# A change to a kernel

A Trainium2 kernel in raw Bass. Each change is traced through the code before it is run; then its result is given, and at the end why.

## The inputs

From the reference program:

~~~python
kernel_name = 'mk_gnn_resnorm_d2_gnn_r32_75f28a'
~~~

The reference program's inputs, by name, type and shape:

~~~text
x: float32 [3125, 128]
src: int32 [100000]
dst: int32 [100000]
edge_type_16: int32 [100000]
edge_weight: float32 [100000]
L0_gnn_W: float32 [128, 128]
L0_gnn_b: float32 [128]
L0_gnn_gamma: float32 [128]
L0_gnn_beta: float32 [128]
L1_gnn_W_rel: float32 [3, 16, 128, 128]
L1_gnn_b_rel: float32 [3, 128]
L1_gnn_W_loop: float32 [3, 128, 128]
L1_gnn_W_gat: float32 [3, 128, 128]
L1_gnn_attn_l: float32 [3, 4, 32]
L1_gnn_attn_r: float32 [3, 4, 32]
L1_gnn_b_gat: float32 [3, 128]
L1_gnn_W_fuse: float32 [256, 128]
L1_gnn_b_fuse: float32 [128]
L1_gnn_W_gate: float32 [129, 128]
L1_gnn_b_gate: float32 [128]
~~~

## The kernel

This version passes the check below. Parts that the changes do not touch are left out, as marked.

~~~python
import numpy as np
import concourse.bass as bass
from concourse import mybir
from contextlib import ExitStack
F32 = mybir.dt.float32
I32 = mybir.dt.int32
BF16 = mybir.dt.bfloat16
F16 = mybir.dt.float16
ALU = mybir.AluOpType
ACT = mybir.ActivationFunctionType
AX = mybir.AxisListType.X
D = 128
N = 3125
E = 100000
R = 16
H = 4
DH = D // H
L = 3
P = 125
TILES = E // P
KT = 4
PASSES = TILES // KT
NP = 5
TS = NP * KT
RING = (0, 1, 2, 0, 1)
SUPERS = PASSES // NP
W = 20
RC = R * W
HC = H * W
CH = 500
CHUNKS = -(-N // CH)
NPAD = CHUNKS * CH
CT = CH // P
CH2 = CT * D
PARTS = 3
SPLIT = D + H
ROW = SPLIT + PARTS * D // 2
SLOTS = TS // CT
LOOPED = (CHUNKS - 1) // 2 * 2
ER_EARLY = 2
LOOPED_ROWS = SLOTS // 2 * 2
SR = 100
SC = E // SR
SK = SC // P
HK = SK // 2
NR = -(-N // W)
FAR = 1.0e30
NONE = -1.0e28
WIDE = 60.0
WEIGHT_LOADS = 13 + 2 * L
EMPTY = 1.0e-37
OUT_PARTS = ((0, 8), (8, 16), (16, N // P))
EPS = 1e-5
SLOPE = 0.2
def spread(ap, dim, n):
    ap = ap.unsqueeze(dim)
    shape = list(ap.shape)
    shape[dim] = n
    return ap.broadcast_to(shape)
def chunks(engine, looped):
    with engine.Fori(0, looped // 2) as two:
        for b in range(2):
            yield engine.snap(two * 2 + b), CT, b
    for c in range(looped, CHUNKS):
        yield c, min(CT, N // P - c * CT), c % 2
def build(nc, x, src, dst, etype, eweight, w0, b0, gamma, beta, wrel, brel, wloop, wgat,
          attnl, attnr, bgat, wfuse, bfuse, wgate, bgate, out, tables, x1_dram, most_dram):
    ctx = ExitStack()
    with ctx:
        def sb(name, shape, dt=F32):
            return ctx.enter_context(nc.sbuf_tensor(name, shape, dt))
        def psum(name, shape):
            return ctx.enter_context(nc.psum_tensor(name, shape, F32))
        def sem(name):
            return ctx.enter_context(nc.semaphore(name))
        ident = sb("ident", [128, 128])
        ones = sb("ones", [128, 128])
        mean_w = sb("mean_w", [128, 128])
        iota = sb("iota", [128, 160])
        pidx_i = sb("pidx_i", [128, 1], I32)
        pidx = sb("pidx", [128, 1])
        eps = sb("eps", [128, 1])
        wrel_sb = sb("wrel_sb", [128, R, D])
        wloop_sb = sb("wloop_sb", [128, L, D])
        wgat_sb = sb("wgat_sb", [128, L, D])
        wfuse_sb = sb("wfuse_sb", [128, 2, D])
        wgate_sb = sb("wgate_sb", [128, D])
        w0t = sb("w0t", [128, D])
        cols = sb("cols", [128, 8 + 2 * L])
        GAMMA, BETA, BFUSE, BGATE, WTW, GB, TW = range(7)
        BREL, BGAT = 8, 8 + L
        centre = sb("centre", [128, 2, D])
        row_w = sb("row_w", [128, SPLIT])
        wl = sb("wl", [128, L, H])
        wr = sb("wr", [128, L, H])
        wr_b = sb("wr_b", [128, H, P])
        dst_t = sb("dst_t", [P, TILES])
        ety_t = sb("ety_t", [P, TILES])
        src_t = sb("src_t", [P, TILES + TS], I32)
        gmin0 = sb("gmin0", [P, PASSES])
        gbase = sb("gbase", [P, PASSES])
        base_i = sb("base_i", [P, SUPERS, 8], I32)
        rounds_f = sb("rounds_f", [P, 2])
        rounds_i = sb("rounds_i", [P, 1], I32)
        er_b = sb("er_b", [128, H, NPAD])
        acc = sb("acc", [128, 3, NPAD])
        h_t = sb("h_t", [128, NPAD])
        el_all = sb("el_all", [P, CHUNKS * CT, H])
        gmx = sb("gmx", [P, H])
        idx = sb("idx", [P, 2, TS], I32)
        rows = sb("rows", [P, TS, ROW])
        var = sb("var", [P, 3, CHUNKS * CT])
        rows_b = rows[:, :, :].bitcast(BF16)
        rel = sb("rel", [P, 3, KT, RC], BF16)
        wts = sb("wts", [P, 3, KT, HC])
        agg_flat = sb("agg_flat", [128, 5 * CH])
        agg = agg_flat[:, 0:NP * (RC + HC)].rearrange("p (a c) -> p a c", a=NP)
        part = sb("part", [128, 3, NP * W])
        ld = sb("ld", [P, TILES])
        iota16 = sb("iota16", [P, RC], F16)
        far = sb("far", [P, TS, W])
        relkey = sb("relkey", [P, TILES])
# ... lines 123 to 132 left out
        el_wide = small[:, 110:111].bitcast(I32)
        head_of, win_of = small[0:HC, 40:40 + H], small[0:HC, 50:50 + W]
        most_col, most_rhs = small[0:HC, 100:101], small[0:HC, 75:75 + W]
        most_el = acc[0:H, 0, :]
        iota_i = agg_flat[:, 0:RC].bitcast(I32)
        stage = [agg_flat[:, i * CH:(i + 1) * CH] for i in range(5)]
        staged = [sb("staged", [128, CH]), stage[0]]
        er_flat = er_b[:, :, :].rearrange("p a b -> p (a b)")
# ... lines 141 to 149 left out
        bank = [banks[:, i, :] for i in range(8)]
        pair = [banks[0:P, k:k + 2, :].rearrange("p b (t c) -> p (b t) c", c=512 // 2) for k in (4, 6)]
        s = {}
        def S(name):
            if name not in s:
                s[name] = sem(name)
            return s[name]
# ... lines 157 to 159 left out
        WRITES = (-(-CHUNKS // 2), CHUNKS // 2)
# ... lines 161 to 237 left out
        def _(pool):
            nc.gpsimd.iota(iota_i, [[1, RC]], base=0, channel_multiplier=0).then_inc(S("iotas"), 1)
            nc.gpsimd.iota(pidx_i[:, :], [[0, 1]], base=0, channel_multiplier=1).then_inc(S("iotas"), 1)
            nc.gpsimd.memset(ones[:, :], 1.0).then_inc(S("ones_set"), 1)
            nc.gpsimd.memset(mean_w[:, :], 1.0 / D).then_inc(S("ones_set"), 1)
            nc.gpsimd.memset(eps[:, :], EPS).then_inc(S("passes_done"), NP)
# ... lines 244 to 252 left out
            def restart(done):
                pool.nop(nofuse=True)
                pool.dma_reset(gather_sems)
                pool.sem_clear(gather_sems)
                pool.sem_inc(S(done), 1)
            for stage_no in range(L + 1):
# ... lines 259 to 307 left out
                def stage_features(c, tiles, b, n, source, ready, count):
                    pool.wait_ge(S(ready), count)
                    pool.wait_ge(S("rows_major"), n + 1)
                    pool.nop(nofuse=True)
                    nc.gpsimd.tensor_copy(staged[b][:, 0:tiles * P], source[:, bass.ds(c * CH, tiles * P)]
                                          ).then_inc(S("staged"), 1)
# ... lines 314 to 322 left out
                if stage_no < L:
                    nc.gpsimd.memset(acc[:, 0:2, :], 0.0)
                    nc.gpsimd.memset(acc[:, 2, :], EMPTY).then_inc(S("sums_cleared"), 1)
                    pool.wait_ge(S("rows_major"), k0 + CHUNKS + 2)
                    nc.gpsimd.memset(agg_flat[:, :], 0.0).then_inc(S("zeros_set"), 1)
        @block.tensor
        def _(pe):
            def mm(o, a, b, start=True, stop=True):
                return nc.tensor.matmul(o, a, b, start=start, stop=stop)
            pe.wait_ge(S("ident_set"), 1)
# ... lines 333 to 344 left out
            for k in range(4):
                t = mm(bank[2][0:P, k * SR:(k + 1) * SR], ones[0:SR, 0:P],
                       seq_f[2][:, k * SR:(k + 1) * SR])
            t.then_inc(S("spans_spread"), 1)
# ... lines 349 to 352 left out
            t.then_inc(S("loops_transposed"), 1)
            mm(bank[6][:, 0:L], wfuse_sb[:, 0, :], cols[:, BREL:BREL + L], True, False)
            mm(bank[6][:, 0:L], wfuse_sb[:, 1, :], cols[:, BGAT:BGAT + L], False, True).then_inc(S("biases_fused"), 1)
            pe.wait_ge(S("w0_scaled"), 1)
            mm(bank[3][:, D:2 * D], centre[:, 0, :], w0t[:, :]).then_inc(S("w0_folded"), 1)
            mm(bank[7][0:P, 0:D], stage[3][:, D:D + P], stage[4][:, 0:D]).then_inc(S("beta_row"), 1)
            pe.wait_ge(S("loops_kept"), 1)
            for l in range(L):
                m = mm(bank[0][:, l * D:(l + 1) * D], stage[2][:, l * D:(l + 1) * D], wfuse_sb[:, 0, :])
            m.then_inc(S("loops_fused"), 1)
            pe.wait_ge(S("weight_rows"), 1)
            mm(bank[4][:, 0:1], ones[0:SR, :], small[0:SR, 8:9]).then_inc(S("weight_total"), 1)
            pe.wait_ge(S("rounds_set"), 1)
            wide = pe.alloc_register("wide")
            rounds = pe.value_load(rounds_i[0:1, 0:1], min_val=1, max_val=NR)
            def rows_product(n, tiles, b, width, w):
                pe.wait_ge(S("staged"), n + 1)
                pe.wait_ge(S("pair_kept"), n + 1)
                for k in range(tiles):
                    t = mm(pair[b][:, k, 0:width], staged[b][:, k * P:(k + 1) * P], w)
                t.then_inc(S("rows_major"), 1)
            def spread_er(c, tiles, l):
                width = tiles * P + (W if tiles < CT else 0)
                for h in range(H):
                    pe.wait_ge(S("er_kept"), (c + l * CHUNKS) * H + (h + 1))
                    mm(bank[6 + h % 2][0:P, 0:width], wr_b[:, h, :], h_t[:, bass.ds(c * CH, width)]
                       ).then_inc(S("er_major"), 1)
            def project(stage_no, qa):
                pe.wait_ge(S("agg_kept"), qa * NP + 2 * stage_no)
                pe.wait_ge(S("part_ready"), qa + stage_no)
                for r in range(R):
                    mm(bank[4][:, 0:NP * W], wrel_sb[:, r, :], agg[:, :, r * W:(r + 1) * W],
                       r == 0, r == R - 1)
                for h in range(H):
                    m = mm(bank[5][h * DH:(h + 1) * DH, 0:NP * W],
                           wgat_sb[:, stage_no - 1, h * DH:(h + 1) * DH],
                           agg[:, :, RC + h * W:RC + (h + 1) * W])
                m.then_inc(S("projected"), 1)
            for stage_no in range(L + 1):
                if stage_no:
                    pe.wait_ge(wrel_loaded, 16 * stage_no)
                    l = stage_no - 1
                    pe.wait_ge(S("pair_kept"), (stage_no + 1) * CHUNKS + 2)
                    pe.nop(nofuse=True)
                    with pe.Fori(0, ER_EARLY) as c:
                        spread_er(c, CT, l)
                    pe.wait_ge(S("el_max"), stage_no)
                    nc.tensor.transpose(bank[5][0:2 * H, 0:P], small[0:P, 0:2 * H], ident[0:P, 0:P]
                                        ).then_inc(S("el_max_t"), 1)
                    pe.wait_ge(S("el_diag"), stage_no)
                    mm(bank[2][0:P, 0:2 * H], ones[0:2 * H, 0:P], small[0:2 * H, 20:20 + 2 * H]
                       ).then_inc(S("el_max_b"), 1)
                    l = stage_no - 1
                    with pe.Fori(ER_EARLY, CHUNKS - 1) as c:
                        spread_er(c, CT, l)
                    spread_er(CHUNKS - 1, N // P - (CHUNKS - 1) * CT, l)
                    pe.wait_ge(S("el_wide_set"), stage_no)
                    pe.nop(nofuse=True)
                    pe.load(wide, el_wide[0:1, :])
                    with pe.If_eq(wide, 1):
                        pe.wait_ge(S("er_kept"), CHUNKS * H * stage_no + 2)
                        with pe.Fori(0, rounds) as j:
                            with pe.Fori(0, PASSES) as g:
                                pe.wait_ge(S(f"most_cols{l}"), j * PASSES + (g + 2))
                                nc.tensor.transpose(bank[7][0:HC, 0:P], mwin_f[:, 0, :], ident[0:P, 0:P]
                                                    ).then_inc(S(f"most_turned{l}"), 1)
                                pe.wait_ge(S(f"most_spread{l}"), j * PASSES + (g + 1))
                                mm(bank[2][0:H, 0:W], head_of, most_rhs).then_inc(S(f"most_heads{l}"), 1)
                        pe.wait_ge(S(f"most_kept{l}"), rounds * PASSES)
                        pe.wait_ge(S(f"most_restarted{l}"), rounds + 1)
                        pe.nop(nofuse=True)
                    pe.wait_ge(S("zeros_set"), stage_no)
                    for k in (RING[3], RING[4], 3):
                        m = mm(bank[k][:, 0:RC + HC], ones[:, :], agg_flat[:, 0:RC + HC])
                    m.then_inc(S("banks_zeroed"), 1)
                with pe.Fori(0, rounds) as j:
                    pe.wait_ge(S("restarted"), j + (1 if stage_no == 0 else rounds * stage_no + 1))
                    pe.nop(nofuse=True)
                    with pe.Fori(0, SUPERS) as sp_no:
                        q = pe.snap((rounds * stage_no + j) * SUPERS + sp_no)
                        if stage_no == 0:
                            pe.wait_ge(S("hits_set"), q + 1)
                            pe.wait_ge(S("sum_kept"), q + 1)
                            for i in range(NP):
                                pe.wait_ge(gathered[i], (sp_no + 1) * (16 * KT))
                                for t in range(KT):
                                    m = mm(bank[0][:, i * W:(i + 1) * W], rows[:, i * KT + t, 0:D],
                                           far[:, i * KT + t, :], t == 0, t == KT - 1)
                                m.then_inc(S("passes_done"), 1)
                        else:
                            qa = pe.snap((rounds * (stage_no - 1) + j) * SUPERS + sp_no)
                            for i in range(NP):
                                pe.wait_ge(gathered[i], (sp_no + 1) * (16 * KT))
                                pe.wait_ge(S("onehots"), qa * NP + (i + 1))
                                pe.wait_ge(S("agg_kept"), qa * NP + (2 * (stage_no - 1) + (1, 2, 2, 3, 4)[i]))
                                for t in range(KT):
                                    for k in range(PARTS):
                                        c0 = 2 * SPLIT + k * D
                                        mm(bank[RING[i]][:, 0:RC], rows_b[:, i * KT + t, c0:c0 + D],
                                           rel[:, RING[i], t, :], t == 0 and k == 0, t == KT - 1 and k == PARTS - 1)
                                pe.wait_ge(S("weights_set"), qa * NP + (i + 2))
                                for t in range(KT):
                                    mm(bank[RING[i]][:, RC:RC + HC], rows[:, i * KT + t, 0:D],
                                       wts[:, RING[i], t, :], t == 0, t == KT - 1)
                                if i == 0:
                                    pe.wait_ge(S("den_kept"), qa + stage_no)
                                for t in range(KT):
                                    m = mm(bank[3][:, i * HC:(i + 1) * HC], ones[0:P, :],
                                           wts[:, RING[i], t, :], t == 0, t == KT - 1)
                                m.then_inc(S("passes_done"), 1)
                                if i == 0:
                                    project(stage_no, qa)
                if stage_no:
                    project(stage_no, pe.snap(rounds * (SUPERS * stage_no)))
                if stage_no == 0:
                    for c, tiles, b in chunks(pe, LOOPED):
                        rows_product(c, tiles, b, 2 * D, centre[:, :, :].rearrange("p a d -> p (a d)"))
                    for c in range(CHUNKS):
                        last = min((c + 1) * CT, N // P)
                        pe.wait_ge(S("x1_rows"), 1 + [last <= b for _, b in OUT_PARTS].index(True))
                        if c >= 2:
                            pe.wait_ge(S("h_set"), c - 1)
                        for k in range(c * CT, last):
                            t = nc.tensor.transpose(bank[c % 2][:, (k - c * CT) * P:(k - c * CT + 1) * P],
                                                    normed_rows[:, k, :], ident[0:P, 0:P])
                        t.then_inc(S("x1_turned"), 1)
                else:
                    l = stage_no - 1
                    pe.wait_ge(S("sums_ready"), stage_no + 1)
                    pe.nop(nofuse=True)
                    for c, tiles, b in chunks(pe, LOOPED):
                        n = c + l * CHUNKS
                        width = tiles * P
                        cc = bass.ds(c * CH, width)
                        pe.wait_ge(S("h_set"), n + CHUNKS)
                        mm(bank[1][:, 0:width], wfuse_sb[:, 0, :], acc[:, 0, cc], True, False)
                        mm(bank[1][:, 0:width], wloop_sb[:, l, :], h_t[:, cc], False, False)
                        pe.wait_ge(S("branches"), n + 1)
                        mm(bank[1][:, 0:width], wfuse_sb[:, 1, :], acc[:, 1, cc], False, True).then_inc(S("fused"), 1)
                    if l == 0:
                        for c, tiles, b in chunks(pe, LOOPED):
                            width = tiles * P
                            pe.wait_ge(S("gate_in"), c + 1)
                            pe.wait_ge(S("gate_set"), c + 1)
                            mm(bank[2][:, 0:width], wgate_sb[:, :], acc[:, 0, bass.ds(c * CH, width)]
                               ).then_inc(S("gated"), 1)
                for c, tiles, b in chunks(pe, LOOPED):
# ... lines 500 to 505 left out
        def _(dve):
            v = nc.vector
            def linker(name, base=0):
                n = [0]
                def link(ins):
                    n[0] += 1
                    ins.then_inc(S(name), 1)
                    dve.wait_ge(S(name), base + n[0])
                return link
# ... lines 515 to 534 left out
            for a in range(3):
                for half in range(2):
                    dve.wait_ge(S("edges_transposed"), 2 * a + half + 1)
                    o = dsts[a][:, 0:TILES].rearrange("p (t k) -> p k t", k=SK)[:, half * HK:(half + 1) * HK, :]
                    i_ = bank[half][0:P, 0:HK * SR].rearrange("p (k t) -> p k t", t=SR)
                    ins = v.tensor_scalar(o, i_, scale[a], None, ALU.mult)
                    ins.then_inc(S("edges_tiled"), 1)
            dve.wait_ge(S("edges_tiled"), 6)
            for k, c in enumerate((0, 1, 4, 5)):
# ... lines 544 to 546 left out
            for k in range(4):
                o = (gmin0[:, :], gspan)[k // 2].rearrange("p (t a) -> p a t", a=2)[:, k % 2, :]
                ins = v.tensor_copy(o, bank[2][0:P, k * SR:(k + 1) * SR])
            link(ins)
            link(v.tensor_reduce(rounds_f[:, 0:1], gspan, AX, ALU.max))
            link(v.tensor_scalar(base_f[:, 0:NR], iota[0:P, 0:NR], float(W), None, ALU.mult))
# ... lines 553 to 583 left out
            for i, o in enumerate((wl, wr)):
                link(v.tensor_tensor(attn_b[i], attn_b[i], wgat_sb[:, :, :].rearrange("p l d -> p (l d)"), ALU.mult))
                ins = v.tensor_reduce(o[:, :, :].rearrange("p l h -> p (l h)"),
                                      attn_b[i].rearrange("p (g j) -> p g j", j=DH), AX, ALU.add)
                link(ins)
            wide = dve.alloc_register("wide")
            rounds = dve.value_load(rounds_i[0:1, 0:1], min_val=1, max_val=NR)
# ... lines 591 to 593 left out
            def add_part(n3, addr, name, base, done):
                lk = linker(name, base)
                for i in range(NP):
                    a = acc[:, 0:n3, bass.ds(addr[i], W)]
                    ins = v.tensor_tensor(a, a, part[:, 0:n3, i * W:(i + 1) * W], ALU.add)
                    if i < NP - 1:
                        lk(ins)
                ins.then_inc(S(done), 1)
            cur = [dve.alloc_register(f"base{i}") for i in range(NP)]
            prev = [dve.alloc_register(f"prev{i}") for i in range(NP)]
            def values(regs):
                return [dve.snap(r_, min_val=0, max_val=N) for r_ in regs]
# ... lines 606 to 622 left out
            def end_round(name, j, keyed):
                nk = 7 if keyed else 3
                v.tensor_scalar(gbase[:, :], gbase[:, :], float(W), None, ALU.add).then_inc(S(name), 1)
                dve.wait_ge(S(name), j * (nk + 1) + (nk + 1))
                dve.nop(nofuse=True)
            def find_most(l):
                lk = linker(f"most_start{l}")
                lk(v.tensor_reduce(head_of, ident[0:HC, 0:HC].rearrange("p (h w) -> p h w", w=W), AX, ALU.add))
                lk(v.tensor_reduce(win_of, ident[0:HC, 0:HC].rearrange("p (h w) -> p w h", w=W), AX, ALU.add))
                v.memset(mwin_f[0:1, 0, 0:1], 0.0).then_inc(S(f"most_cols{l}"), 1)
                lk(v.memset(most_el, -FAR))
                lk(v.tensor_copy(gbase[:, :], gmin0[:, :]))
                with dve.Fori(0, rounds) as j:
                    start_round(f"most_round{l}", j, False)
                    with dve.Fori(0, SUPERS) as sp_no:
# ... lines 638 to 646 left out
                        for i in range(NP):
# ... lines 648 to 653 left out
                            dve.wait_ge(S(f"most_turned{l}"), n + 1)
                            lk(v.tensor_reduce(most_col, bank[7][0:HC, 0:P], AX, ALU.max))
                            v.tensor_scalar(most_rhs, win_of, most_col, None, ALU.mult
                                            ).then_inc(S(f"most_spread{l}"), 1)
# ... lines 658 to 669 left out
            def sweep(stage_no, exact):
# ... lines 671 to 673 left out
                with dve.Fori(0, rounds) as j:
# ... lines 675 to 682 left out
                    with dve.Fori(0, SUPERS) as sp_no:
                        q = dve.snap((rounds * stage_no + j) * SUPERS + sp_no)
                        ql = dve.snap(j * SUPERS + sp_no)
                        dve.load(cur, base_i[0:1, bass.ds(sp_no, 1), 0:NP])
                        bases = values(cur)
                        ld_s = spread(ld[:, bass.ds(sp_no * TS, TS)], 2, W)
                        cols_w = spread(iota[0:P, 0:W], 1, TS)
                        if stage_no == 0:
                            dve.wait_ge(S("passes_done"), (q + 1) * NP)
                            v.tensor_tensor(far[:, :, :], cols_w, ld_s, ALU.is_equal
                                            ).then_inc(S("hits_set"), 1)
                            dve.wait_ge(S("sum_ready"), q + 1)
                            add_part(1, bases, "added0", ql * (NP - 1), "sum_kept")
                        else:
                            qa = dve.snap((rounds * l + j) * SUPERS + sp_no)
                            lk = linker("far_steps", qa * 2)
                            lk(v.tensor_tensor(far[:, :, :], cols_w, ld_s, ALU.not_equal))
                            lk(v.tensor_scalar(far[:, :, :], far[:, :, :], -FAR, None, ALU.mult))
                            for i in range(NP):
                                g0 = i * KT
                                lk = linker("score_steps", (qa * NP + i) * 3)
                                er_w = er_b[0:P, :, bass.ds(bases[i], W)]
                                dve.wait_ge(gathered[i], (sp_no + 1) * (16 * KT))
                                v.tensor_tensor(raw, spread(far[:, g0:g0 + KT, :], 2, H),
                                                spread(rows[:, g0:g0 + KT, D:D + H], 3, W), ALU.add)
                                most = mwin[:, 0, :, :] if exact else spread(gmx[:, :], 2, W)
                                if exact:
                                    dve.wait_ge(S(f"window_loaded{l}"), ((ql * NP) + (i + 1)) * 16)
                                lk(v.tensor_tensor(mwin[:, 0, :, :], er_w, most, ALU.add))
                                v.tensor_tensor(raw, raw, spread(er_w, 1, KT), ALU.add)
                                lk(v.scalar_tensor_tensor(out=mwin[:, 1, :, :], in0=mwin[:, 0, :, :], scalar=SLOPE,
                                                          in1=mwin[:, 0, :, :], op0=ALU.mult, op1=ALU.max))
                                if exact:
                                    v.memset(small[0:1, 131:132], 0.0).then_inc(S(f"window_used{l}"), 1)
                                dve.wait_ge(S("weights_set"), qa * NP + (i + 1))
                                lk(v.scalar_tensor_tensor(out=score_f, in0=raw_f, scalar=SLOPE, in1=raw_f,
                                                          op0=ALU.mult, op1=ALU.max))
                                v.tensor_tensor(score_f, score_f,
                                                spread(mwin[:, 1, :, :].rearrange("p h w -> p (h w)"), 1, KT),
                                                ALU.subtract).then_inc(S("scores_set"), 1)
                                dve.wait_ge(S("passes_done"), q * NP + (4, 5, 5, 6, 7)[i])
                                for t in range(KT):
                                    ins = v.tensor_scalar(rel[:, RING[i], t, :], iota16[:, :],
                                                          relkey[:, bass.ds(sp_no * TS + (g0 + t), 1)], None,
                                                          ALU.is_equal)
                                ins.then_inc(S("onehots"), 1)
                                if i == 2:
                                    addr = values(prev)
                                    dve.wait_ge(S("part_ready"), qa + (stage_no + 1))
                                    add_part(3, addr, "added", qa * (NP - 1), "part_kept")
                            for a, b in zip(prev, bases):
                                dve.reg_mov(a, b)
                    end_round("rounds_layer" if stage_no else "rounds_first", jl, stage_no > 0)
            for stage_no in range(L + 1):
                l = stage_no - 1
                if stage_no:
                    lk = linker("largest_el", (stage_no - 1) * 5)
                    dve.wait_ge(S("el_kept"), CHUNKS * stage_no)
                    els = el_all[:, 0:N // P, :].rearrange("p n h -> p h n")
                    v.tensor_reduce(small[0:P, 0:H], els, AX, ALU.max)
                    lk(v.tensor_reduce(small[0:P, 8:8 + H], els, AX, ALU.min))
                    v.tensor_scalar(small[0:P, H:2 * H], small[0:P, 8:8 + H], -1.0, None, ALU.mult
                                    ).then_inc(S("el_max"), 1)
                    dve.wait_ge(S("el_max_t"), stage_no)
                    lk(v.tensor_reduce(small[0:2 * H, 16:17], bank[5][0:2 * H, 0:P], AX, ALU.max))
                    v.tensor_scalar(small[0:2 * H, 20:20 + 2 * H], ident[0:2 * H, 0:2 * H], small[0:2 * H, 16:17],
                                    None, ALU.mult).then_inc(S("el_diag"), 1)
                    dve.wait_ge(S("el_max_b"), stage_no)
                    lk(v.tensor_copy(gmx[:, :], bank[2][0:P, 0:H]))
                    lk(v.tensor_tensor(small[0:P, 30:30 + H], gmx[:, :], bank[2][0:P, H:2 * H], ALU.add))
                    lk(v.tensor_reduce(small[0:P, 35:36], small[0:P, 30:30 + H], AX, ALU.max))
                    v.tensor_scalar(el_wide[0:P, :], small[0:P, 35:36], WIDE, None, ALU.is_gt
                                    ).then_inc(S("el_wide_set"), 1)
                    dve.wait_ge(S("sums_cleared"), stage_no)
                    dve.wait_ge(S("el_wide_set"), stage_no)
                    dve.nop(nofuse=True)
                    for r_ in prev:
                        dve.reg_mov(r_, 0)
                    dve.load(wide, el_wide[0:1, :])
                    with dve.If_eq(wide, 1):
                        find_most(l)
                if stage_no:
                    with dve.If_eq(wide, 1):
                        sweep(stage_no, True)
                    with dve.Else():
                        sweep(stage_no, False)
                else:
                    sweep(0, False)
                if stage_no:
                    qe = dve.snap(rounds * (SUPERS * stage_no))
                    addr = values(prev)
                    dve.wait_ge(S("part_ready"), qe + (stage_no + 1))
                    add_part(3, addr, "added_last", l * (NP - 1), "part_kept")
                lr = min(stage_no, L - 1)
                v.tensor_copy(row_w[:, D:SPLIT], wl[:, lr, :])
                v.tensor_copy(wr_b[:, :, :], spread(wr[:, lr, :], 2, P)).then_inc(S("sums_ready"), 1)
                def squares_sum(c, tiles, n):
                    dve.wait_ge(S("squared"), n + 1)
                    v.tensor_reduce(var[:, 0, bass.ds(c * CT, tiles)],
                                    squares[:, bass.ds(c * CH2, tiles * D)].rearrange("p (k d) -> p k d", d=D),
                                    AX, ALU.add).then_inc(S("var_set"), 1)
                def deviation(n):
                    v.tensor_scalar(var[:, 1, 0:N // P], var[:, 0, 0:N // P], 1.0 / D, None, ALU.mult).then_inc(S("var_mean"), 1)
                    dve.wait_ge(S("deviation"), n + 1)
                    v.reciprocal(var[:, 2, 0:N // P], var[:, 2, 0:N // P]).then_inc(S("var_inverse"), 1)
                    dve.wait_ge(S("var_inverse"), n + 1)
                per_node = lambda k, a=0, b=N // P: spread(var[:, k, a:b], 2, D)
                if stage_no == 0:
                    for c, tiles, b in chunks(dve, LOOPED):
                        squares_sum(c, tiles, c)
                    dve.wait_ge(S("var_set"), CHUNKS)
                    deviation(0)
                    dve.wait_ge(S("pair_kept"), CHUNKS + 2)
                    lk = linker("residual_steps")
                    lk(v.tensor_tensor(normed_rows, normed_rows, per_node(2), ALU.mult))
                    lk(v.tensor_tensor(normed_rows, normed_rows, x_rows, ALU.add))
                    lk(v.tensor_reduce(var[:, 0, 0:N // P], normed_rows, AX, ALU.add))
                    lk(v.tensor_scalar(var[:, 1, 0:N // P], var[:, 0, 0:N // P], 1.0 / D, None, ALU.mult))
                    v.tensor_tensor(normed_rows, normed_rows, per_node(1), ALU.subtract).then_inc(S("x1_centred"), 1)
                    dve.wait_ge(S("x1_squared"), 1)
                    lk(v.tensor_reduce(var[:, 0, 0:N // P], squares_rows, AX, ALU.add))
                    deviation(1)
                    for a, b in OUT_PARTS:
                        v.tensor_tensor(normed_rows[:, a:b, :], normed_rows[:, a:b, :], per_node(2, a, b), ALU.mult
                                        ).then_inc(S("x1_rows"), 1)
                else:
                    fb = l * CHUNKS
                    for c, tiles, b in chunks(dve, LOOPED):
                        cc = bass.ds(c * CH, tiles * P)
                        v.reciprocal(acc[:, 2, cc], acc[:, 2, cc]).then_inc(S("den_inverse"), 1)
                        dve.wait_ge(S("den_inverse"), c + (fb + 1))
                        v.tensor_tensor(acc[:, 1, cc], acc[:, 1, cc], acc[:, 2, cc], ALU.mult
                                        ).then_inc(S("branches"), 1)
                    if stage_no in (1, L):
                        if stage_no == L:
                            dve.wait_ge(S("x1_back"), 16)
                        for c, tiles, b in chunks(dve, LOOPED):
                            cc = bass.ds(c * CH, tiles * P)
                            dve.wait_ge(S("h_set"), c + (stage_no * CHUNKS + 1))
                            if stage_no == 1:
                                dve.wait_ge(S("gate_set"), c + 2)
                            if stage_no == 1:
                                ins = v.tensor_tensor(h_t[:, cc], h_t[:, cc], acc[:, 2, cc], ALU.mult)
                            else:
                                ins = v.tensor_tensor(h_t[:, cc], h_t[:, cc], er_b[:, 0, cc], ALU.add)
                            ins.then_inc(S("h_changed"), 1)
                if stage_no < L:
                    k0 = stage_no * CHUNKS
                    for c, tiles, b in chunks(dve, LOOPED_ROWS):
                        slot = bass.ds((c % SLOTS if isinstance(c, int) else c) * CT, tiles)
                        full = rows[:, slot, 0:D]
                        piece = [rows_b[:, slot, 2 * SPLIT + k * D:2 * SPLIT + (k + 1) * D] for k in range(PARTS)]
                        left = rest[:, 0:tiles, :]
                        lk = linker("piece_steps", (c + k0) * 2)
                        dve.wait_ge(S("pair_kept"), c + (k0 + CHUNKS + 3))
                        lk(v.tensor_tensor(left, full, piece[0], ALU.subtract))
                        v.tensor_copy(el_all[:, bass.ds(c * CT, tiles), :], rows[:, slot, D:SPLIT]
                                      ).then_inc(S("el_kept"), 1)
                        lk(v.tensor_copy(piece[1], left))
                        v.tensor_tensor(piece[2], left, piece[1], ALU.subtract).then_inc(S("table_rows"), 1)
                        dve.wait_ge(S("table_rows"), c + (k0 + 1))
                else:
                    for c, tiles, b in chunks(dve, LOOPED):
                        squares_sum(c, tiles, c + CHUNKS)
                    dve.wait_ge(S("var_set"), 2 * CHUNKS)
                    deviation(2)
                    for a, b in OUT_PARTS:
                        v.tensor_tensor(normed_rows[:, a:b, :], normed_rows[:, a:b, :], per_node(2, a, b), ALU.mult
                                        ).then_inc(S("out_rows"), 1)
        @block.scalar
        def _(act):
            a_ = nc.scalar
            act.wait_ge(S("rounds_set"), 1)
            rounds = act.value_load(rounds_i[0:1, 0:1], min_val=1, max_val=NR)
            act.wait_ge(S("passes_done"), NP)
            act.wait_ge(S("folded"), 1)
            def centred_kept(c, tiles, b, part_no):
                a_.activation(squares[:, bass.ds(c * CH2, tiles * D)].rearrange("p (k d) -> p k d", d=D),
                              pair[b][:, 0:tiles, 0:D], ACT.Square).then_inc(S("squared"), 1)
                a_.activation(normed[:, bass.ds(c * CH2, tiles * D)].rearrange("p (k d) -> p k d", d=D),
                              pair[b][:, 0:tiles, part_no * D:(part_no + 1) * D], ACT.Copy).then_inc(S("pair_kept"), 1)
            def deviation(n):
                act.wait_ge(S("var_mean"), n + 1)
                a_.activation(var[:, 2, 0:N // P], var[:, 1, 0:N // P], ACT.Sqrt, bias=eps[0:P, 0:1]).then_inc(S("deviation"), 1)
            def keep_agg(i, q):
                act.wait_ge(S("passes_done"), q * NP + (i + (NP + 1)))
                a_.activation(agg[:, i, :], bank[RING[i]][:, 0:RC + HC], ACT.Copy).then_inc(S("agg_kept"), 1)
            def keep_den(qa, stage_no):
                act.wait_ge(S("part_kept"), qa + stage_no)
                for h in range(H):
                    den = bank[3][h * DH:(h + 1) * DH, 0:NP * HC].rearrange("p (i g w) -> p i g w", g=H, w=W)
                    ins = a_.activation(part[h * DH:(h + 1) * DH, 2, :].rearrange("p (i w) -> p i w", w=W),
                                        den[:, :, h, :], ACT.Copy)
                ins.then_inc(S("den_kept"), 1)
            def keep_part(qa, stage_no):
                act.wait_ge(S("projected"), qa + stage_no)
                a_.activation(part[:, 0, :], bank[4][:, 0:NP * W], ACT.Copy)
                a_.activation(part[:, 1, :], bank[5][:, 0:NP * W], ACT.Copy).then_inc(S("part_ready"), 1)
            for stage_no in range(L + 1):
                if stage_no:
                    a_.activation(small[:, 150:151], eps[:, 0:1], ACT.Exp)
                    for c, tiles, b in chunks(act, LOOPED):
                        width = tiles * P + (W if tiles < CT else 0)
                        for h in range(H):
                            act.wait_ge(S("er_major"), (c + (stage_no - 1) * CHUNKS) * H + (h + 1))
                            a_.activation(er_b[0:P, h, bass.ds(c * CH, width)], bank[6 + h % 2][0:P, 0:width], ACT.Copy
                                          ).then_inc(S("er_kept"), 1)
                    act.wait_ge(S("banks_zeroed"), stage_no)
                with act.Fori(0, rounds) as j:
                    with act.Fori(0, SUPERS) as sp_no:
                        q = act.snap((rounds * stage_no + j) * SUPERS + sp_no)
                        if stage_no == 0:
                            act.wait_ge(S("passes_done"), (q + 2) * NP)
                            a_.activation(part[:, 0, :], bank[0][:, 0:NP * W], ACT.Copy).then_inc(S("sum_ready"), 1)
                        else:
                            qa = act.snap((rounds * (stage_no - 1) + j) * SUPERS + sp_no)
                            def exponent(i):
                                act.wait_ge(S("scores_set"), qa * NP + (i + 1))
                                a_.activation(wts[:, RING[i], :, :], score_f, ACT.Exp
                                              ).then_inc(S("weights_set"), 1)
                            keep_agg(3, q - 1)
                            exponent(0)
                            keep_agg(4, q - 1)
                            keep_den(qa, stage_no)
                            exponent(1)
                            keep_part(qa, stage_no)
                            keep_agg(0, q)
                            exponent(2)
                            keep_agg(1, q)
                            exponent(3)
                            keep_agg(2, q)
                            exponent(4)
                if stage_no:
                    qe = act.snap(rounds * (SUPERS * stage_no))
                    q = act.snap(rounds * (SUPERS * (stage_no + 1)))
                    keep_agg(3, q - 1)
                    keep_agg(4, q - 1)
                    keep_den(qe, stage_no)
                    keep_part(qe, stage_no)
                if stage_no == 0:
                    for c, tiles, b in chunks(act, LOOPED):
                        act.wait_ge(S("rows_major"), c + 3)
                        centred_kept(c, tiles, b, 1)
                    deviation(0)
                    act.wait_ge(S("x1_centred"), 1)
                    a_.activation(squares_rows, normed_rows, ACT.Square).then_inc(S("x1_squared"), 1)
                    deviation(1)
                    for c in range(CHUNKS):
                        act.wait_ge(S("x1_turned"), c + 1)
                        n = min(CH, N - c * CH)
                        a_.activation(h_t[:, c * CH:c * CH + n], bank[c % 2][:, 0:n], ACT.Copy
                                      ).then_inc(S("h_set"), 1)
                else:
                    l = stage_no - 1
                    if l == 0:
                        act.wait_ge(S("x1_saved"), 16)
                    for c, tiles, b in chunks(act, LOOPED):
                        width = tiles * P
                        cc = bass.ds(c * CH, width)
                        act.wait_ge(S("fused"), c + (l * CHUNKS + 1))
                        if l == 0:
                            a_.activation(acc[:, 0, cc], bank[1][:, 0:width], ACT.Identity,
                                          bias=cols[:, BREL + l:BREL + l + 1]).then_inc(S("gate_in"), 1)
                        a_.activation(h_t[:, cc], bank[1][:, 0:width], ACT.Relu,
                                      bias=cols[:, BREL + l:BREL + l + 1]).then_inc(S("h_set"), 1)
                    if l == 0:
                        for c, tiles, b in chunks(act, LOOPED):
                            width = tiles * P
                            act.wait_ge(S("gated"), c + 1)
                            a_.activation(acc[:, 2, bass.ds(c * CH, width)], bank[2][:, 0:width], ACT.Sigmoid,
                                          bias=cols[:, GB:GB + 1]).then_inc(S("gate_set"), 1)
                k0 = (stage_no + 1) * CHUNKS
                for c, tiles, b in chunks(act, LOOPED_ROWS):
                    if stage_no < L and isinstance(c, int) and c >= SLOTS:
                        act.wait_ge(table_written[(c - SLOTS) % 2], 16 * (stage_no * WRITES[(c - SLOTS) % 2] + 1))
                    act.wait_ge(S("rows_major"), c + (k0 + 3))
                    if stage_no < L:
                        slot = bass.ds((c % SLOTS if isinstance(c, int) else c) * CT, tiles)
                        a_.activation(rows_b[:, slot, 2 * SPLIT:2 * SPLIT + D], pair[b][:, 0:tiles, 0:D], ACT.Copy)
# ... lines 962 to 967 left out
NAMES = ["x", "src", "dst", "edge_type_16", "edge_weight", "L0_gnn_W", "L0_gnn_b", "L0_gnn_gamma", "L0_gnn_beta",
         "L1_gnn_W_rel", "L1_gnn_b_rel", "L1_gnn_W_loop", "L1_gnn_W_gat", "L1_gnn_attn_l", "L1_gnn_attn_r",
         "L1_gnn_b_gat", "L1_gnn_W_fuse", "L1_gnn_b_fuse", "L1_gnn_W_gate", "L1_gnn_b_gate"]
def kernel(**inputs):
# ... lines 972 to 975 left out
    for name in NAMES:
        a = np.ascontiguousarray(inputs[name])
        arrays[f"in_{name}"] = a
        args.append(nc.dram_tensor(f"in_{name}", a.shape, mybir.dt.from_np(a.dtype), kind="ExternalInput").ap())
    out = nc.dram_tensor("out_x", (N, D), F32, kind="ExternalOutput").ap()
    tables = [nc.dram_tensor(f"table{l}", (N, ROW), F32, kind="Internal").ap() for l in range(L)]
    x1_dram = nc.dram_tensor("x1_t", (D, NPAD), F32, kind="Internal").ap()
    most_dram = nc.dram_tensor("most_el", (H, NPAD), F32, kind="Internal").ap()
# ... lines 984 to 986 left out
~~~

## The check

Each version is built for the chip and then run in the instruction-level simulator with its race detector on. The run must end, and the outputs must be finite and agree with the reference within bounds. A version can fail by a data race, a semaphore race, a deadlock, NaN or inf, wrong values, a read of memory that it has not written, or a refusal by the build. The simulator fills memory that was never written with NaN and refuses most reads of bytes that still belong to an earlier tile.

## Change 1, to the kernel above

~~~diff
--- before.py
+++ after.py
@@ -37,7 +37,7 @@
 ROW = SPLIT + PARTS * D // 2
 SLOTS = TS // CT
 LOOPED = (CHUNKS - 1) // 2 * 2
-ER_EARLY = 2
+ER_EARLY = 3
 LOOPED_ROWS = SLOTS // 2 * 2
 SR = 100
 SC = E // SR
@@ -422,9 +422,7 @@
                         pe.wait_ge(S(f"most_restarted{l}"), rounds + 1)
                         pe.nop(nofuse=True)
                     pe.wait_ge(S("zeros_set"), stage_no)
-                    for k in (RING[3], RING[4], 3):
-                        m = mm(bank[k][:, 0:RC + HC], ones[:, :], agg_flat[:, 0:RC + HC])
-                    m.then_inc(S("banks_zeroed"), 1)
+                    pe.wait_ge(S("banks_zeroed"), stage_no)
                 with pe.Fori(0, rounds) as j:
                     pe.wait_ge(S("restarted"), j + (1 if stage_no == 0 else rounds * stage_no + 1))
                     pe.nop(nofuse=True)
@@ -753,6 +751,9 @@
                     lk(v.tensor_reduce(small[0:P, 35:36], small[0:P, 30:30 + H], AX, ALU.max))
                     v.tensor_scalar(el_wide[0:P, :], small[0:P, 35:36], WIDE, None, ALU.is_gt
                                     ).then_inc(S("el_wide_set"), 1)
+                    for k in (RING[3], RING[4], 3):
+                        ins = v.memset(bank[k][:, 0:RC + HC], 0.0)
+                    ins.then_inc(S("banks_zeroed"), 1)
                     dve.wait_ge(S("sums_cleared"), stage_no)
                     dve.wait_ge(S("el_wide_set"), stage_no)
                     dve.nop(nofuse=True)
~~~

### Trace

1. The hunks in order.
 - `ER_EARLY = 3`: the PE loops `pe.Fori(0, ER_EARLY)` and `pe.Fori(ER_EARLY, CHUNKS - 1)` split at 3; banks 6 and 7, `er_major`, `er_kept`.
 - PE: three matmuls into banks 0, 1, 3 (`RING[3]`, `RING[4]`, 3) reading `agg_flat[:, 0:400]` go, with their `banks_zeroed` increment; a PE wait `banks_zeroed >= stage_no` is added. The `zeros_set` wait stays on PE.
 - DVE: after `el_wide_set`, three memsets of `bank[k][:, 0:400]` for k = 0, 1, 3; the last increments `banks_zeroed`.

2. Does the loop split change a count? N=3125 and CH=500 give CHUNKS=7. Chunks 0..2 run early, 3..5 in the second Fori, 6 last. `er_kept` targets are computed from c, so nothing shifts. ACT answers each `er_major` in its own chunk loop without waiting on `el_max`, so PE's three early chunks cannot block on DVE. Closed.

3. Are the memsets legal and wide enough? The banks are F32 and VectorE may write 4-byte PSUM elements. RC=320 and HC=80 make 400 columns, inside a 512-column bank. `keep_agg` reads `0:RC + HC` = 400; `keep_den` reads `0:NP * HC` = 400. Every byte read at the first super is covered.

4. Do the written-bits matter, since the Trainium skill's PSUM page says VectorE writes neither set nor clear them? The first later matmuls on these banks have start set: `t == 0 and k == 0` for `rel`, `t == 0` for `wts` and for bank 3. They overwrite, so no accumulation rests on the memset zeros.

5. Can a memset meet an earlier user of banks 0, 1, 3? At stage 1 the last users of banks 0 and 1 are the `x1_turned` transposes and ACT's `h_set` copies; later they are `keep_agg(3, q - 1)` on bank 0, ACT's `h_set` activations of the `fused` products on bank 1 and `keep_den` on bank 3. ACT issues `pair_kept` for the table rows after all of these. DVE reaches the memsets through its `pair_kept` waits and through `el_max_b`, which PE raises after waiting on `pair_kept` at `(stage_no + 1) * CHUNKS + 2`. Meanwhile PE works on banks 2, 5, 6, 7 and ACT on 6 and 7. No bank conflict there.

6. Is `banks_zeroed` sound as a semaphore? One DVE increment per stage 1..3, with PE and ACT waiting at `stage_no`. DVE's route to it needs `el_max_t` and `el_max_b`, both raised by PE before its new wait. No cycle.

7. What did the removed block order besides the banks? Previously PE waited `zeros_set`, then incremented `banks_zeroed`, and ACT waited on that. ACT was thereby after Pool's `nc.gpsimd.memset(agg_flat[:, :], 0.0).then_inc(S("zeros_set"), 1)`. Now the increment comes from DVE. Before it DVE waits `el_kept`, `el_max_t` and `el_max_b`; PE raises the last two before its `zeros_set` wait. DVE's `sums_cleared` wait is after the memsets, and Pool raises it before the `agg_flat` memset anyway.

8. Does ACT have another path to that memset? After `banks_zeroed` its first work is `keep_agg(3, q - 1)`, writing `agg[:, 3, :]`, that is `agg_flat` columns 1200..1599. Its wait is `passes_done >= (q-1)*5 + 9 = q*5 + 4`. The initial NP plus earlier stages already give q*5 + 5, so it is met at once. The earlier `er_major` waits come from `spread_er`, ahead of PE's `zeros_set` wait. `scores_set`, which follows gathers, is waited only in `exponent(0)`, after this write.

9. So Pool's memset of all 2500 columns and ACT's write of 1200..1599 are unordered by the printed lines at stages 1, 2 and 3. Pool waits only on `rows_major`. In time the 28 `er_b` copies probably leave Pool well ahead, but elapsed time is not an ordering. Landing late, the memset would write the same zeros, so values would likely survive; the race detector still sees two unordered writes.

10. Could left-out lines order them? The issuer of `wrel_loaded`, which PE awaits before `spread_er`, is not shown; nothing printed ties it to `zeros_set`. PE's own `project` reads of `agg` stay protected by its kept `zeros_set` wait.

11. Weighing: bank contents, accumulation and semaphore counts hold. The lost transitive order between Pool's `agg_flat` memset and ACT's first `keep_agg` is the fault, present at each layer start. The forecast is a data race on SBUF.

Verdict before the run: it fails with a data race (chance of passing: 14 in 100).

### Result

The version failed with a data race.

~~~text
RaceCondition: Single-core race (core 0)
WRITE(agg_flat) without proper synchronization with prior op WRITE(agg_flat) which is Pool instruction #870, but this WRITE is only synchronized with Pool instructions through #867.
Prior Instruction I-747 :  PL Memset wait:S[rows_major]>=16 out=[dt.float32@agg_flat_set:[[2500, 128], [1, 2500]]] mode=Const constant=0  update:S[zeros_set]++1
Current Instruction I-8426 : ACT Activation wait:S[passes_done]>=R[Activation_tmp_8423] out=[dt.float32@agg_flat_set+1200:[[2500, 128], [1, 400]]] in=[dt.float32@banks_set:[[4096, 128], [1, 400]], 0, 1, 0] func=ActivationFunctionType.Copy  update:S[agg_kept]++1
~~~

## Trying a fix

Step 9 found it, with steps 7 and 8: prior write I-747 is Pool's agg_flat memset (Pool #870, raising zeros_set); I-8426 is ACT's keep_agg(3, q - 1) at offset 1200, ordered only through Pool #867. ACT needs its own zeros_set wait.

~~~diff
--- before.py
+++ after.py
@@ -890,4 +890,5 @@
                                           ).then_inc(S("er_kept"), 1)
                     act.wait_ge(S("banks_zeroed"), stage_no)
+                    act.wait_ge(S("zeros_set"), stage_no)
                 with act.Fori(0, rounds) as j:
                     with act.Fori(0, SUPERS) as sp_no:
~~~

Pool raises zeros_set once per layer, with the agg_flat memset itself, so the ACT wait orders every keep_agg after it. Pool's printed wait there is for rows_major, raised in the previous stage, so no cycle appears. No count changes. The remaining risk is a PSUM race at the DVE memsets that this fault hid; pair_kept and el_max_b appear to order them after the banks' earlier users. Chance of passing: 86 in 100.

The patched version passed the check.

The pass confirms that the missing `zeros_set` order on ACT was the fault; the patched version was not run on a chip. The patch cures it and keeps all of the change, giving up only the overlap of Pool's memset with ACT's first `keep_agg`. "ACT needs its own zeros_set wait" is too strong: a DVE wait on `zeros_set` before the last bank memset would reach ACT through `banks_zeroed`. The `ER_EARLY` hunk was not tested alone.

## Why change 1 failed

A wait carries the order of whatever the incrementing engine had waited on before the increment, and the message reports the pair once no such chain is left. In the passing kernel PE waited on `zeros_set` before it raised `banks_zeroed`, so one ACT wait covered both.

On a chip the code suggests no wrong value: the unordered ACT writes copy zeroed banks 0 and 1, and `keep_agg(0, q)` waits for a PE pass issued behind PE's kept `zeros_set` wait. Not run on a chip.

The trace in hindsight. Steps 7 to 9 decided it, and their reading of the lost order holds.

Step 10 left open that the unseen issuer of `wrel_loaded` might order the pair; the result settles that it does not. Step 9's remark that the values would likely survive was not tested by the run, which stopped at the race. The patched version, with one added ACT wait, shows no other failure under this check, so the bank and `ER_EARLY` doubts that steps 2 to 6 closed stay closed there.

To carry over. When a semaphore's increment moves to another engine, list what the old incrementer had done and waited on first, and check that every waiter whose accesses rest on that order still gets it, through the new incrementer or by another wait.
